# A change to a kernel

A Trainium2 kernel in raw Bass. Each change is traced through the code before it is run; then its result is given, and at the end why.

## The inputs

From the reference program:

~~~python
kernel_name = 'mk_dlrm_tower_d1_rec_r8_c0af91'
~~~

The reference program's inputs, by name, type and shape:

~~~text
dense_ctx: float32 [1024, 16]
ids: int32 [1024, 39]
tbl_0: float32 [1000, 16]
tbl_1: float32 [12500, 16]
tbl_2: float32 [1250, 16]
tbl_3: float32 [12500, 16]
tbl_4: float32 [12500, 16]
tbl_5: float32 [125000, 16]
tbl_6: float32 [1250, 16]
tbl_7: float32 [1000, 16]
tbl_8: float32 [1000, 16]
tbl_9: float32 [1250, 16]
tbl_10: float32 [12500, 16]
tbl_11: float32 [1000, 16]
tbl_12: float32 [125000, 16]
tbl_13: float32 [1000, 16]
tbl_14: float32 [12500, 16]
tbl_15: float32 [1000, 16]
tbl_16: float32 [12500, 16]
tbl_17: float32 [12500, 16]
tbl_18: float32 [12500, 16]
tbl_19: float32 [1000, 16]
tbl_20: float32 [125000, 16]
tbl_21: float32 [1250, 16]
tbl_22: float32 [12500, 16]
tbl_23: float32 [12500, 16]
tbl_24: float32 [125000, 16]
tbl_25: float32 [1250, 16]
tbl_26: float32 [12500, 16]
tbl_27: float32 [12500, 16]
tbl_28: float32 [125000, 16]
tbl_29: float32 [125000, 16]
tbl_30: float32 [12500, 16]
tbl_31: float32 [1000, 16]
tbl_32: float32 [1250, 16]
tbl_33: float32 [1250, 16]
tbl_34: float32 [12500, 16]
tbl_35: float32 [12500, 16]
tbl_36: float32 [12500, 16]
tbl_37: float32 [1250, 16]
tbl_38: float32 [12500, 16]
W_top1: float32 [272, 512]
b_top1: float32 [512]
W_top2: float32 [512, 256]
b_top2: float32 [256]
W_top3: float32 [256, 1]
L0_rec_W1: float32 [128, 39, 39]
L0_rec_b1: float32 [128]
L0_rec_W2: float32 [128, 128, 39]
L0_rec_b2: float32 [128]
~~~

## The kernel

This version passes the check below.

~~~python
from contextlib import ExitStack
import numpy as np
import concourse.bass as bass
from concourse import mybir
F32 = mybir.dt.float32
F32R = mybir.dt.float32r
I32 = mybir.dt.int32
ALU = mybir.AluOpType
ACT = mybir.ActivationFunctionType
AX = mybir.AxisListType
P = 128
B, M, D = 1024, 39, 16
S = 128
NCTX, N1, N2 = 16, 512, 256
DC = 4
CH = DC * P
TILES = B // P
CPT = D // DC
CHUNKS = TILES * CPT
CTS = CHUNKS * DC
KP = 3
EARLY = 32
ROW = D * P
Z_GROUPS = (range(0, 1), range(1, 4), range(4, 7))
NF = 7
NK = M // 2 + 1
F_ROWS = [M * min(KP, NK - KP * t) for t in range(NF)]
MB = 4
NB = -(-M // MB)
BANK_M = [range(MB * k, min(MB * k + MB, M)) for k in range(NB)]
A_BANKS = (0, 2, 4, 6, 8)
V_BANKS = tuple(k for k in range(NB) if k not in A_BANKS)
NA, NV = len(A_BANKS), len(V_BANKS)
V_BEFORE = [sum(len(BANK_M[k]) for k in V_BANKS[:i]) for i in range(NV + 1)]
VM = V_BEFORE[NV]
GB = DC * NB
MAKE_AT = (1, 4, 7, 10, 13, 16, 19)
CONTRACT_AT = (7, 10, 13, 16, 19, 22, 25)
X1_AT = 27
X1L_AT = 31
P1_AT = 34
P1_FOLD_AT = 38
LIFT_AT = (10, 15)
LIFT_COPY_AT = (12, 17)
REP_AT = 26
MERGE_AT = (22, 27, 29)
FOLD_AT = 36
BATCHES = (range(0, 4), range(4, 7))
BATCH_IN = (17, 29)
MLP_AT = (2, 4, 9, 14, 19, 24, 30, 36)
MLP_UNITS = (1, 3, 3, 3, 3, 4, 4, 2)
MLP_STEPS = len(MLP_AT)
RING = 5
P_RING = 3
E_SLOTS = 3
def pair_weights(w1):
    w1 = np.asarray(w1)
    ahead = np.zeros((P, NF, S), w1.dtype)
    back = np.zeros((P, NF, S), w1.dtype)
    for t in range(NF):
        for k in range(KP * t, min(KP * t + KP, NK)):
            for h in range(M):
                p = (k - KP * t) * M + h
                ahead[p, t] = w1[:, h, (h + k) % M]
                if k:
                    back[p, t] = w1[:, (h + k) % M, h]
    return ahead, back
def build(nc, dram, tables, out):
    with ExitStack() as ctx:
        def sb(name, shape, dt=F32):
            return ctx.enter_context(nc.sbuf_tensor(name, shape, dt))
        def ps(name, shape, dt=F32):
            return ctx.enter_context(nc.psum_tensor(name, shape, dt))
        def sem(name):
            return ctx.enter_context(nc.semaphore(name))
        w2h = sb("w2h", [P, M * S], F32R)
        w2l = sb("w2l", [P, M * S], F32R)
        w1 = sb("w1", [P, NF, S])
        wt1 = sb("wt1", [P, 3, N1])
        wt2 = sb("wt2", [P, N1 // P, N2])
        wt3 = sb("wt3", [P, N2 // P])
        bias1 = sb("bias1", [P, 1])
        b2_row = sb("b2_row", [P, S])
        biast1 = sb("biast1", [P, N1 // P])
        biast2 = sb("biast2", [P, N2 // P])
        ident_f = sb("ident_f", [P, P])
        ctx_t = sb("ctx_t", [P, B])
        idx = sb("idx", [P, TILES, M], I32)
        emb = sb("emb", [P, E_SLOTS, M * D])
        e_t = sb("e_t", [P, 5, P])
        z = sb("z", [P, 2, NF + 1, CH])
        x1h = sb("x1h", [P, 2, CH], F32R)
        x1l = sb("x1l", [P, 2, CH], F32R)
        p1acc = sb("p1acc", [P, CH])
        prod = sb("prod", [P, P_RING, NA, CH])
        tree = sb("tree", [P, 2, NA * 2 * S])
        a_sum = sb("a_sum", [P, 2, DC, S])
        acc = sb("acc", [P, 2, 2, DC, S])
        t_sum = sb("t_sum", [P, DC, S])
        p2acc = sb("p2acc", [P, DC, S])
        p1 = sb("p1", [P, B])
        p2 = sb("p2", [P, 4, S])
        p2t = sb("p2t", [P, CH])
        h1 = sb("h1", [P, N1 // P, CH])
        h2 = sb("h2", [P, N2 // P, CH])
        y = sb("y", [1, B])
        w2_f = prod[:, :, :, :].rearrange("p r a n -> p (r a n)")[:, 0:M * S]
        w1_back = tree[:, :, :].rearrange("p r n -> p (r n)")[:, 0:NF * S]
        e_rep = ps("e_rep", [P, CH])
        l1_acc = ps("l1_acc", [P, CH])
        misc = ps("misc", [P, CH])
        bank = ps("bank", [P, RING, CH])
        tail1 = [e_rep[:, 0:P], l1_acc[:, 0:P], misc[:, 0:P], bank[:, 0, 0:P]]
        tail_t, tail3 = bank[:, 1, 0:P], bank[:, 1, 0:P]
        tail2 = [bank[:, 2, 0:P], bank[:, 3, 0:P]]
        back_stage = bank[:, 3:5, :].rearrange("p r n -> p (r n)")[:, 0:NF * S]
        e_rows = [nc.dram_tensor(f"e_rows{r}", ((M + NK - 1) * ROW,), F32) for r in range(2)]
        in_idx0, in_idx, in_ident = sem("in_idx0"), sem("in_idx"), sem("in_ident")
        in_w1, in_w2, in_small = sem("in_w1"), sem("in_w2"), sem("in_small")
        in_emb = [sem(f"in_emb{s}") for s in range(E_SLOTS)]
        out_done = sem("out_done")
        in_late = [sem(f"in_late{s}") for s in range(E_SLOTS)]
        in_rep = [sem(f"in_rep{r}") for r in range(2)]
        et_stored = [sem(f"et_stored{r}") for r in range(2)]
        in_z = [[sem(f"in_z{r}_{k}") for k in range(len(Z_GROUPS))] for r in range(2)]
        back_staged, w1_summed = sem("back_staged"), sem("w1_summed")
        w2h_cast, w2_staged, w2l_made = sem("w2h_cast"), sem("w2_staged"), sem("w2l_made")
        lifted, et_ready, rep_ready = sem("lifted"), sem("et_ready"), sem("rep_ready")
        f_made, f_used = sem("f_made"), sem("f_used")
        x1_relu, x1h_done, x1l_done, l1_free = sem("x1_relu"), sem("x1h_done"), sem("x1l_done"), sem("l1_free")
        p1_done = sem("p1_done")
        bank_ready, a_free, v_step = sem("bank_ready"), sem("a_free"), sem("v_step")
        in_sum = [sem(f"in_sum{r}") for r in range(2)]
        sum3, sum2, sum1, sum0 = sem("sum3"), sem("sum2"), sem("sum1"), sem("sum0")
        sum_first = sem("sum_first")
        merge_step, p2_done = sem("merge_step"), sem("p2_done")
        mlp_mm, mlp_act = sem("mlp_mm"), sem("mlp_act")
        tail_mm, tail_act = sem("tail_mm"), sem("tail_act")
        def wait(eng, s, value):
            if value > 0:
                eng.wait_ge(s, value)
        W2_PIECES = [(CH * k, min(CH * k + CH, M * S)) for k in range(NB)]
        def gathers_before(ct):
            return min((TILES - 1) * M, -(-M * (ct + 9) // 16))
        def wait_early(eng, tile):
            eng.wait_ge(in_emb[tile % E_SLOTS], 16 * EARLY * (tile // E_SLOTS + 1))
        def wait_late(eng, tile):
            eng.wait_ge(in_late[tile % E_SLOTS], 16 * (M - EARLY) * (tile // E_SLOTS + 1))
        def v_steps(ct, i):
            return ct * VM + V_BEFORE[i]
        def wait_bank_free(eng, n):
            ct, k = divmod(n - RING, NB)
            if n < RING:
                return
            if k in A_BANKS:
                eng.wait_ge(a_free, ct * NA + A_BANKS.index(k) + 1)
            else:
                eng.wait_ge(v_step, v_steps(ct, V_BANKS.index(k) + 1))
        block = ctx.enter_context(nc.Block())
        @block.sync
        def _(sp):
            sp.dma_start(idx[:, 0, :], dram["ids"][0:P, :]).then_inc(in_idx0, 16)
            sp.dma_start(ident_f[:, :], dram["ident"]).then_inc(in_ident, 16)
            sp.dma_start(w1_back, dram["w1_back"].rearrange("p t s -> p (t s)")).then_inc(in_w1, 16)
            sp.dma_start(w1[:, :, :], dram["w1_ahead"]).then_inc(in_w1, 16)
            sp.dma_start(idx[:, 1:, :], dram["ids"][P:, :].rearrange("(t p) f -> p t f", p=P)).then_inc(in_idx, 16)
            for g in range(3):
                a, b = 13 * g * S, 13 * (g + 1) * S
                sp.dma_start(w2_f[:, a:b], dram["w2"][:, a:b]).then_inc(in_w2, 16)
            sp.dma_start(bias1[:, :], dram["b1"]).then_inc(in_small, 16)
            sp.dma_start(b2_row[:, :], dram["b2"]).then_inc(in_small, 16)
            sp.dma_start(wt1[:, 0:2, :], dram["W_top1"][0:2 * S, :].rearrange("(k p) n -> p k n", p=P)
                         ).then_inc(in_small, 16)
            sp.dma_start(wt1[0:NCTX, 2, :], dram["W_top1"][2 * S:, :]).then_inc(in_small, 16)
            sp.dma_start(ctx_t[0:NCTX, :], dram["ctx_t"]).then_inc(in_small, 16)
            sp.dma_start(wt2[:, :, :], dram["W_top2"].rearrange("(k p) n -> p k n", p=P)).then_inc(in_small, 16)
            sp.dma_start(wt3[:, :], dram["W_top3"]).then_inc(in_small, 16)
            sp.dma_start(biast1[:, :], dram["b_top1"]).then_inc(in_small, 16)
            sp.dma_start(biast2[:, :], dram["b_top2"]).then_inc(in_small, 16)
            def rows_at(tile, f, ap):
                return bass.AP(tensor=e_rows[tile % 2], offset=f * ROW, ap=ap)
            def store_rows(tile):
                r = tile % 2
                if tile >= 2:
                    for k in range(len(Z_GROUPS)):
                        sp.wait_ge(in_z[1][k], 48 * 2 * (tile - 1))
                    sp.wait_ge(in_rep[1], 48 * 2 * (tile - 1))
                sp.wait_ge(et_ready, 2 * tile + 1)
                sp.dma_start(rows_at(tile, 0, [[P, P], [8 * ROW, 4], [1, P]]), e_t[:, 0:4, :]).then_inc(et_stored[r], 16)
                sp.dma_start(rows_at(tile, M, [[P, P], [8 * ROW, 2], [1, P]]), e_t[:, 0:2, :]).then_inc(et_stored[r], 16)
                sp.dma_start(rows_at(tile, M + 16, [[P, 48], [1, P]]), e_t[0:48, 2, :]).then_inc(et_stored[r], 16)
                sp.wait_ge(et_ready, 2 * tile + 2)
                sp.dma_start(rows_at(tile, 32, [[P, 112], [1, P]]), e_t[0:112, 4, :]).then_inc(et_stored[r], 16)
            def load_shifted(f):
                tile, q = divmod(f, CPT)
                r = f % 2
                sp.wait_ge(et_stored[tile % 2], 64 * (tile // 2 + 1))
                wait(sp, f_used, NF * (f - 1))
                wait(sp, rep_ready, f - 1)
                def piece(h, t, n):
                    return bass.AP(tensor=e_rows[tile % 2], offset=(KP * t + h) * ROW + q * CH,
                                   ap=[[ROW, M], [KP * ROW, n], [1, CH]])
                for h in range(KP):
                    first = bass.AP(tensor=e_rows[tile % 2], offset=q * CH, ap=[[ROW, M], [1, CH]])
                    sp.dma_start(z[h * M:(h + 1) * M, r, NF, :], first).then_inc(in_rep[r], 16)
                for k, ts in enumerate(Z_GROUPS):
                    for h in range(KP):
                        n = sum(KP * t + h < NK for t in ts)
                        sp.dma_start(z[h * M:(h + 1) * M, r, ts[0]:ts[0] + n, :], piece(h, ts[0], n)
                                     ).then_inc(in_z[r][k], 16)
            def store(i):
                a, b = BATCHES[i][0] * P, (BATCHES[i][-1] + 1) * P
                sp.wait_ge(mlp_act, MLP_STEPS * (i + 1))
                sp.dma_start(out[a:b, :].rearrange("n o -> o n"), y[0:1, a:b]).then_inc(out_done, 16)
            for f in range(CHUNKS):
                if f % CPT == 0:
                    store_rows(f // CPT)
                load_shifted(f)
                if f == BATCH_IN[0] + 5:
                    store(0)
            store(1)
            sp.wait_ge(tail_act, 8)
            sp.dma_start(out[B - P:, :].rearrange("n o -> o n"), y[0:1, B - P:]).then_inc(out_done, 16)
            sp.wait_ge(out_done, 16 * 3)
        @block.gpsimd
        def _(pool):
            def gather(n):
                tile, f = divmod(n, M)
                if f == 0 and tile == 0:
                    pool.wait_ge(in_idx0, 16)
                if f == 0 and tile == 1:
                    pool.wait_ge(in_idx, 16)
                if f == 0 and tile >= E_SLOTS:
                    last = (tile - E_SLOTS + 1) * CPT * DC
                    pool.wait_ge(v_step, v_steps(last, 0))
                    pool.wait_ge(a_free, last * NA)
                    pool.wait_ge(lifted, (tile - E_SLOTS + 1) * 2)
                nc.gpsimd.indirect_dma_start(
                    out=emb[:, tile % E_SLOTS, f * D:(f + 1) * D], out_offset=None, in_=tables[f],
                    in_offset=bass.IndirectOffsetOnAxis(ap=idx[:, tile, f:f + 1], axis=0),
                ).then_inc((in_emb if f < EARLY else in_late)[tile % E_SLOTS], 16)
            def products(ct):
                return prod[:, ct % P_RING, :, :].rearrange("p a n -> p (a n)")
            def add_by_transfer(ct):
                pool.wait_ge(a_free, (ct + 1) * NA)
                half = 2 * NA * S
                nc.gpsimd.dma_start(products(ct)[:, 0:half], products(ct)[:, half:2 * half], accum_op=ALU.add
                                    ).then_inc(in_sum[ct % 2], 16)
            def add_first(ct):
                half = 2 * NA * S
                pool.wait_ge(a_free, (ct + 1) * NA)
                nc.gpsimd.tensor_tensor(products(ct)[:, 0:half], products(ct)[:, 0:half], products(ct)[:, half:2 * half],
                                        ALU.add).then_inc(sum_first, 1)
            def add_quarters(ct):
                n = NA * S
                if ct < CTS - 1:
                    pool.wait_ge(in_sum[ct % 2], 16 * (ct // 2 + 1))
                else:
                    pool.wait_ge(sum_first, 1)
                wait(pool, sum0, ct - 1)
                if ct == 0:
                    pool.wait_ge(w1_summed, 1)
                nc.gpsimd.tensor_tensor(tree[:, ct % 2, 0:n], products(ct)[:, 0:n], products(ct)[:, n:2 * n], ALU.add
                                        ).then_inc(sum3, 1)
            def add_inner(ct):
                pool.wait_ge(sum3, ct + 1)
                t = tree[:, ct % 2, :]
                n = NA // 2 * S
                nc.gpsimd.tensor_tensor(t[:, 0:n], t[:, 0:n], t[:, n:2 * n], ALU.add).then_inc(sum2, 1)
            def add_pair(ct):
                pool.wait_ge(sum2, ct + 1)
                t = tree[:, ct % 2, :]
                nc.gpsimd.tensor_tensor(t[:, 0:S], t[:, 0:S], t[:, S:2 * S], ALU.add).then_inc(sum1, 1)
            def add_last(ct):
                pool.wait_ge(sum1, ct + 1)
                c, j = divmod(ct, DC)
                if j == 0:
                    wait(pool, merge_step, 3 * (c - 1))
                t = tree[:, ct % 2, :]
                last = (NA - 1) * S if NA % 2 else 2 * S
                nc.gpsimd.tensor_tensor(a_sum[:, c % 2, j, :], t[:, 0:S], t[:, last:last + S], ALU.add).then_inc(sum0, 1)
            for n in range(M):
                gather(n)
            begun = M
            for ct in range(CTS):
                for n in range(begun, M + gathers_before(ct)):
                    gather(n)
                begun = max(begun, M + gathers_before(ct))
                if ct < CTS - 1:
                    add_by_transfer(ct)
                if ct:
                    add_quarters(ct - 1)
                if ct > 1:
                    add_pair(ct - 2)
                if ct:
                    add_inner(ct - 1)
                if ct > 1:
                    add_last(ct - 2)
            add_pair(CTS - 2)
            add_last(CTS - 2)
            add_first(CTS - 1)
            add_quarters(CTS - 1)
            add_inner(CTS - 1)
            add_pair(CTS - 1)
            add_last(CTS - 1)
        @block.scalar
        def _(act):
            act.wait_ge(in_w1, 32)
            nc.scalar.copy(back_stage, w1_back).then_inc(back_staged, 1)
            for k, (a, b) in enumerate(W2_PIECES):
                act.wait_ge(in_w2, 16 * 3)
                nc.scalar.copy(w2h[:, a:b], w2_f[:, a:b]).then_inc(w2h_cast, 1)
                wait(act, w2l_made, k - 2)
                nc.scalar.copy(bank[:, k % 3, 0:b - a], w2_f[:, a:b]).then_inc(w2_staged, 1)
            act.wait_ge(in_small, 16 * 9)
            def copy_lifted(tile, half):
                act.wait_ge(lifted, 2 * tile + half + 1)
                if tile and not half:
                    act.wait_ge(et_stored[(tile - 1) % 2], 64 * ((tile - 1) // 2 + 1))
                if half:
                    nc.scalar.copy(e_t[0:112, 4, :], misc[0:112, 0:P]).then_inc(et_ready, 1)
                else:
                    nc.scalar.copy(e_t[:, 0:4, :], misc[:, :].rearrange("p (k n) -> p k n", k=4)).then_inc(et_ready, 1)
            def copy_rep(f):
                act.wait_ge(in_rep[f % 2], 48 * (f // 2 + 1))
                wait(act, f_made, NF * f)
                nc.scalar.copy(e_rep[0:KP * M, :], z[0:KP * M, f % 2, NF, :]).then_inc(rep_ready, 1)
            def end_layer1(f):
                act.wait_ge(f_used, NF * (f + 1))
                nc.scalar.activation(l1_acc[:, :], l1_acc[:, :], ACT.Relu, bias=bias1[:, 0:1]).then_inc(x1_relu, 1)
                act.wait_ge(x1_relu, f + 1)
                wait(act, bank_ready, (f - 1) * GB)
                nc.scalar.copy(x1h[:, f % 2, :], l1_acc[:, :]).then_inc(x1h_done, 1)
            def scale_bank(ct, i):
                k, tile, d = A_BANKS[i], ct // (CPT * DC), ct % D
                act.wait_ge(bank_ready, ct * NB + k + 1)
                if i == 0:
                    wait(act, sum3, ct - P_RING + 1)
                    wait_early(act, tile)
                    wait_late(act, tile)
                for n, m in enumerate(BANK_M[k]):
                    last = nc.scalar.activation(prod[:, ct % P_RING, i, n * S:(n + 1) * S],
                                                bank[:, (ct * NB + k) % RING, n * S:(n + 1) * S], ACT.Copy,
                                                scale=emb[:, tile % E_SLOTS, m * D + d:m * D + d + 1])
                last.then_inc(a_free, 1)
            def mlp(i, step):
                tiles = BATCHES[i]
                n = P * len(tiles)
                act.wait_ge(mlp_mm, MLP_STEPS * i + step + 1)
                if step == 0:
                    nc.scalar.copy(p2t[:, 0:n], misc[:, 0:n]).then_inc(mlp_act, 1)
                elif step < 5:
                    nc.scalar.activation(h1[:, step - 1, 0:n], misc[:, 0:n], ACT.Relu, bias=biast1[:, step - 1:step]
                                         ).then_inc(mlp_act, 1)
                elif step < 7:
                    nc.scalar.activation(h2[:, step - 5, 0:n], misc[:, 0:n], ACT.Relu, bias=biast2[:, step - 5:step - 4]
                                         ).then_inc(mlp_act, 1)
                else:
                    a = tiles[0] * P
                    nc.scalar.copy(y[0:1, a:a + n], misc[0:1, 0:n]).then_inc(mlp_act, 1)
            def mlp_tail():
                act.wait_ge(tail_mm, 1)
                nc.scalar.copy(p2t[:, 0:P], tail_t).then_inc(tail_act, 1)
                for o in range(4):
                    act.wait_ge(tail_mm, 2 + o)
                    nc.scalar.activation(h1[:, o, 0:P], tail1[o], ACT.Relu, bias=biast1[:, o:o + 1]
                                         ).then_inc(tail_act, 1)
                for o in range(2):
                    act.wait_ge(tail_mm, 6 + o)
                    nc.scalar.activation(h2[:, o, 0:P], tail2[o], ACT.Relu, bias=biast2[:, o:o + 1]
                                         ).then_inc(tail_act, 1)
                act.wait_ge(tail_mm, 8)
                nc.scalar.copy(y[0:1, B - P:], tail3[0:1, :]).then_inc(tail_act, 1)
            copy_lifted(0, 0)
            copy_lifted(0, 1)
            copy_rep(0)
            for c in range(-1, CHUNKS):
                f = c + 1
                for g in range(GB):
                    if f < CHUNKS and g == X1_AT:
                        end_layer1(f)
                    if c >= 0 and c % CPT == 2 and c // CPT + 1 < TILES and g in LIFT_COPY_AT:
                        copy_lifted(c // CPT + 1, LIFT_COPY_AT.index(g))
                    if f + 1 < CHUNKS and g == REP_AT:
                        copy_rep(f + 1)
                    if c in BATCH_IN:
                        for step in range(MLP_STEPS):
                            if g == MLP_AT[step] + MLP_UNITS[step]:
                                mlp(BATCH_IN.index(c), step)
                    if c >= 0 and g % NB in A_BANKS:
                        scale_bank(c * DC + g // NB, A_BANKS.index(g % NB))
            mlp_tail()
        @block.vector
        def _(dve):
            dve.wait_ge(back_staged, 1)
            nc.vector.tensor_tensor(w1[:, :, :].rearrange("p t s -> p (t s)"),
                                    w1[:, :, :].rearrange("p t s -> p (t s)"), back_stage, ALU.add
                                    ).then_inc(w1_summed, 1)
            for k, (a, b) in enumerate(W2_PIECES):
                dve.wait_ge(w2_staged, k + 1)
                nc.vector.tensor_tensor(w2l[:, a:b], bank[:, k % 3, 0:b - a], w2h[:, a:b].bitcast(F32), ALU.subtract
                                        ).then_inc(w2l_made, 1)
            def make_f(f, t):
                rows = F_ROWS[t]
                dve.wait_ge(rep_ready, f + 1)
                for k, ts in enumerate(Z_GROUPS):
                    if t == ts[0]:
                        dve.wait_ge(in_z[f % 2][k], 48 * (f // 2 + 1))
                nc.vector.tensor_tensor(z[0:rows, f % 2, t, :], e_rep[0:rows, :], z[0:rows, f % 2, t, :], ALU.mult
                                        ).then_inc(f_made, 1)
            def make_x1l(f):
                dve.wait_ge(x1h_done, f + 1)
                nc.vector.tensor_tensor(x1l[:, f % 2, :], l1_acc[:, :], x1h[:, f % 2, :].bitcast(F32), ALU.subtract
                                        ).then_inc(x1l_done, 1)
            def sum_p1(f):
                tile, q = divmod(f, CPT)
                if q == 0:
                    wait(dve, p1_done, tile)
                    nc.vector.tensor_copy(p1acc[:, :], l1_acc[:, :]).then_inc(l1_free, 1)
                    return
                dve.wait_ge(l1_free, f)
                nc.vector.tensor_tensor(p1acc[:, :], p1acc[:, :], l1_acc[:, :], ALU.add).then_inc(l1_free, 1)
            def fold_p1(tile):
                dve.wait_ge(l1_free, CPT * (tile + 1))
                nc.vector.tensor_reduce(p1[:, tile * P:(tile + 1) * P], p1acc[:, :].rearrange("p (d b) -> p b d", d=DC),
                                        AX.X, ALU.add).then_inc(p1_done, 1)
            def scale_add_bank(ct, i):
                k, tile, d = V_BANKS[i], ct // (CPT * DC), ct % D
                c, j = divmod(ct, DC)
                dve.wait_ge(bank_ready, ct * NB + k + 1)
                if i == 0:
                    wait(dve, merge_step, 3 * (c - 1))
                    wait_early(dve, tile)
                    wait_late(dve, tile)
                for n, m in enumerate(BANK_M[k]):
                    step = V_BEFORE[i] + n
                    src = bank[:, (ct * NB + k) % RING, n * S:(n + 1) * S]
                    scale = emb[:, tile % E_SLOTS, m * D + d:m * D + d + 1]
                    dst = acc[:, c % 2, step % 2, j, :]
                    if step >= 2:
                        dve.wait_ge(v_step, ct * VM + step - 1)
                    if step == 1:
                        nc.vector.tensor_scalar(dst, src, scale, None, ALU.mult).then_inc(v_step, 1)
                    else:
                        nc.vector.scalar_tensor_tensor(dst, src, scale, dst if step else b2_row[:, :],
                                                       ALU.mult, ALU.add).then_inc(v_step, 1)
            def merge(c, n, a=0, b=DC, first=0):
                tile, q = divmod(c, CPT)
                step = 3 * c + first
                wait(dve, merge_step, step + n)
                if n == 0:
                    dve.wait_ge(v_step, v_steps(4 * c + b, 0))
                    nc.vector.tensor_tensor(t_sum[:, a:b, :], acc[:, c % 2, 0, a:b, :], acc[:, c % 2, 1, a:b, :], ALU.add
                                            ).then_inc(merge_step, 1)
                if n == 1:
                    dve.wait_ge(sum0, 4 * c + b)
                    nc.vector.tensor_tensor(t_sum[:, a:b, :], t_sum[:, a:b, :], a_sum[:, c % 2, a:b, :], ALU.add
                                            ).then_inc(merge_step, 1)
                if n == 2 and q == 0:
                    wait(dve, p2_done, tile)
                    nc.vector.tensor_scalar(p2acc[:, a:b, :], t_sum[:, a:b, :], 0.0, None, ALU.max
                                            ).then_inc(merge_step, 1)
                if n == 2 and q > 0:
                    nc.vector.scalar_tensor_tensor(p2acc[:, a:b, :], t_sum[:, a:b, :], 0.0, p2acc[:, a:b, :],
                                                   ALU.max, ALU.add).then_inc(merge_step, 1)
            def fold_p2(tile):
                dve.wait_ge(merge_step, 3 * CPT * (tile + 1) + (3 if tile == TILES - 1 else 0))
                if tile == BATCHES[1][0]:
                    dve.wait_ge(mlp_mm, 1)
                if tile == TILES - 1:
                    dve.wait_ge(mlp_mm, MLP_STEPS + 1)
                nc.vector.tensor_reduce(p2[:, tile % 4, :], p2acc[:, :, :].rearrange("p c s -> p s c"), AX.X, ALU.add
                                        ).then_inc(p2_done, 1)
            dve.wait_ge(in_small, 16 * 9)
            for c in range(-1, CHUNKS):
                f = c + 1
                for g in range(GB):
                    if c >= 0 and g % NB in V_BANKS:
                        scale_add_bank(c * DC + g // NB, V_BANKS.index(g % NB))
                    if f < CHUNKS and g in MAKE_AT:
                        make_f(f, MAKE_AT.index(g))
                    if f < CHUNKS and g == X1L_AT:
                        make_x1l(f)
                    if f < CHUNKS and g == P1_AT:
                        sum_p1(f)
                    if f < CHUNKS and f % CPT == CPT - 1 and g == P1_FOLD_AT:
                        fold_p1(f // CPT)
                    if c >= 1 and g in MERGE_AT:
                        merge(c - 1, MERGE_AT.index(g))
                    if c >= CPT and c % CPT == 0 and g == FOLD_AT:
                        fold_p2(c // CPT - 1)
            for n in range(3):
                merge(CHUNKS - 1, n, 0, DC - 1)
            for n in range(3):
                merge(CHUNKS - 1, n, DC - 1, DC, 3)
            fold_p2(TILES - 1)
        @block.tensor
        def _(pe):
            pe.wait_ge(in_ident, 16)
            def lift(tile, half):
                slot = tile % E_SLOTS
                if half:
                    wait_late(pe, tile)
                    pe.wait_ge(et_ready, 2 * tile + 1)
                    nc.tensor.transpose(misc[0:112, 0:P], emb[:, slot, 4 * P:], ident_f[:, :]).then_inc(lifted, 1)
                    return
                wait_early(pe, tile)
                wait(pe, et_ready, 2 * tile)
                wait(pe, mlp_act, MLP_STEPS * sum(c < CPT * tile - 2 for c in BATCH_IN))
                for k in range(4):
                    last = nc.tensor.transpose(misc[:, k * P:(k + 1) * P], emb[:, slot, k * P:(k + 1) * P],
                                               ident_f[:, :])
                last.then_inc(lifted, 1)
            def contract(f, t):
                rows = F_ROWS[t]
                pe.wait_ge(f_made, NF * f + t + 1)
                if t == 0:
                    pe.wait_ge(w1_summed, 1)
                    wait(pe, l1_free, f)
                    wait(pe, x1l_done, f)
                nc.tensor.matmul(l1_acc[:, :], w1[0:rows, t, :], z[0:rows, f % 2, t, :],
                                 start=(t == 0), stop=(t == NF - 1)).then_inc(f_used, 1)
            def layer2_bank(c, j, k):
                ct = c * DC + j
                if j == 0 and k == 0:
                    if c == 0:
                        pe.wait_ge(w2l_made, NB)
                    pe.wait_ge(x1l_done, c + 1)
                n = ct * NB + k
                wait_bank_free(pe, n)
                out_bank = bank[:, n % RING, :]
                a, b = W2_PIECES[k]
                xh, xl = x1h[:, c % 2, j * P:(j + 1) * P], x1l[:, c % 2, j * P:(j + 1) * P]
                ops = [(xh, w2h), (xh, w2l), (xl, w2h)] if k % 2 == 0 else [(xl, w2h), (xh, w2h), (xh, w2l)]
                for n, (x, w) in enumerate(ops):
                    last = nc.tensor.matmul(out_bank[:, 0:b - a], x, w[:, a:b], start=(n == 0), stop=(n == 2))
                last.then_inc(bank_ready, 1)
            def mlp_unit(i, step, unit):
                tiles = BATCHES[i]
                a, n = tiles[0] * P, P * len(tiles)
                if unit == 0:
                    wait(pe, mlp_act, MLP_STEPS * i + step)
                if step == 0:
                    pe.wait_ge(et_ready, 2 * (BATCH_IN[i] // CPT + 1))
                    pe.wait_ge(p2_done, tiles[-1] + 1)
                    pe.wait_ge(in_small, 16 * 9)
                    for k in range(len(tiles)):
                        last = nc.tensor.transpose(misc[:, k * P:(k + 1) * P], p2[:, k, :], ident_f[:, :])
                elif step < 5:
                    o = step - 1
                    w, x = [(wt1[:, 0, :], p1[:, a:a + n]), (wt1[:, 1, :], p2t[:, 0:n]),
                            (wt1[0:NCTX, 2, :], ctx_t[0:NCTX, a:a + n])][unit]
                    if unit == 0:
                        pe.wait_ge(p1_done, tiles[-1] + 1)
                    last = nc.tensor.matmul(misc[:, 0:n], w[:, o * P:(o + 1) * P], x, start=(unit == 0), stop=(unit == 2))
                elif step < 7:
                    o = step - 5
                    last = nc.tensor.matmul(misc[:, 0:n], wt2[:, unit, o * P:(o + 1) * P], h1[:, unit, 0:n],
                                            start=(unit == 0), stop=(unit == 3))
                else:
                    last = nc.tensor.matmul(misc[0:1, 0:n], wt3[:, unit:unit + 1], h2[:, unit, 0:n],
                                            start=(unit == 0), stop=(unit == 1))
                if unit == MLP_UNITS[step] - 1:
                    last.then_inc(mlp_mm, 1)
            def mlp_tail():
                a = B - P
                pe.wait_ge(p1_done, TILES)
                pe.wait_ge(mlp_act, 2 * MLP_STEPS)
                pe.wait_ge(l1_free, CHUNKS)
                pe.wait_ge(f_made, NF * CHUNKS)
                for n in range(CTS * NB, CTS * NB + RING):
                    wait_bank_free(pe, n)
                for o in range(4):
                    nc.tensor.matmul(tail1[o], wt1[0:NCTX, 2, o * P:(o + 1) * P], ctx_t[0:NCTX, a:], start=True, stop=False)
                    nc.tensor.matmul(tail1[o], wt1[:, 0, o * P:(o + 1) * P], p1[:, a:], start=False, stop=False)
                pe.wait_ge(p2_done, TILES)
                nc.tensor.transpose(tail_t, p2[:, 3, :], ident_f[:, :]).then_inc(tail_mm, 1)
                pe.wait_ge(tail_act, 1)
                for o in range(4):
                    nc.tensor.matmul(tail1[o], wt1[:, 1, o * P:(o + 1) * P], p2t[:, 0:P], start=False, stop=True
                                     ).then_inc(tail_mm, 1)
                for k in range(N1 // P):
                    pe.wait_ge(tail_act, 2 + k)
                    for o in range(N2 // P):
                        last = nc.tensor.matmul(tail2[o], wt2[:, k, o * P:(o + 1) * P], h1[:, k, 0:P],
                                                start=(k == 0), stop=(k == 3))
                        if k == 3:
                            last.then_inc(tail_mm, 1)
                for k in range(N2 // P):
                    pe.wait_ge(tail_act, 6 + k)
                    last = nc.tensor.matmul(tail3[0:1, :], wt3[:, k:k + 1], h2[:, k, 0:P], start=(k == 0), stop=(k == 1))
                last.then_inc(tail_mm, 1)
            lift(0, 0)
            lift(0, 1)
            for c in range(-1, CHUNKS):
                f = c + 1
                for g in range(GB):
                    if c >= 0 and c % CPT == 2 and c // CPT + 1 < TILES and g in LIFT_AT:
                        lift(c // CPT + 1, LIFT_AT.index(g))
                    if f < CHUNKS and g in CONTRACT_AT:
                        contract(f, CONTRACT_AT.index(g))
                    if c in BATCH_IN:
                        for step in range(MLP_STEPS):
                            if MLP_AT[step] <= g < MLP_AT[step] + MLP_UNITS[step]:
                                mlp_unit(BATCH_IN.index(c), step, g - MLP_AT[step])
                    if c >= 0:
                        layer2_bank(c, g // NB, g % NB)
            mlp_tail()
def kernel(**inputs):
    from concourse import bacc
    from concourse.bass_utils import run_bass_kernel_spmd
    nc = bacc.Bacc("TRN2", target_bir_lowering=False, num_devices=1)
    arrays = {}
    def load(name, a):
        a = np.ascontiguousarray(a)
        arrays[name] = a
        return nc.dram_tensor(name, a.shape, mybir.dt.from_np(a.dtype), kind="ExternalInput").ap()
    def columns(a):
        return np.asarray(a).reshape(-1, P).T
    ahead, back = pair_weights(inputs["L0_rec_W1"])
    dram = {
        "ids": load("ids", inputs["ids"]),
        "ident": load("ident_const", np.eye(P, dtype=np.float32)),
        "w1_ahead": load("w1_ahead", ahead),
        "w1_back": load("w1_back", back),
        "w2": load("w2_by_h", np.asarray(inputs["L0_rec_W2"]).transpose(1, 2, 0).reshape(S, M * S)),
        "ctx_t": load("ctx_transposed", np.asarray(inputs["dense_ctx"]).T),
        "W_top1": load("w_top1", inputs["W_top1"]),
        "W_top2": load("w_top2", inputs["W_top2"]),
        "W_top3": load("w_top3", columns(inputs["W_top3"])),
        "b1": load("cin_b1", columns(inputs["L0_rec_b1"])),
        "b2": load("cin_b2", np.broadcast_to(np.asarray(inputs["L0_rec_b2"]), (P, S))),
        "b_top1": load("mlp_b1", columns(inputs["b_top1"])),
        "b_top2": load("mlp_b2", columns(inputs["b_top2"])),
    }
    tables = [load(f"tbl_{f}", inputs[f"tbl_{f}"]) for f in range(M)]
    out = nc.dram_tensor("y_out", (B, 1), F32, kind="ExternalOutput").ap()
    build(nc, dram, tables, out)
    result = run_bass_kernel_spmd(nc, [arrays], core_ids=[0])
    return result.results[0]["y_out"]
~~~

## The check

Each version is built for the chip and then run in the instruction-level simulator with its race detector on. The run must end, and the outputs must be finite and agree with the reference within bounds. A version can fail by a data race, a semaphore race, a deadlock, NaN or inf, wrong values, a read of memory that it has not written, or a refusal by the build. The simulator fills memory that was never written with NaN and refuses most reads of bytes that still belong to an earlier tile. The race detector takes semaphore waits and drains, with what follows from them, as order. Queue order serves between TensorE's matmuls and transposes, except in the row-tile case below; on another engine it does not order a compute instruction's write after an earlier compute instruction's read, whatever the distance. It also counts as data races, when nothing orders them, two engines on one PSUM bank and 32-partition quadrant, reads included; two matmuls from different row tiles of one tiling mode into one bank and quadrant; and two Pool instructions in which different Q7 cores both read or both write the same 16 partitions, the cores being counted from each operand's start partition. A wait on an engine's compute instruction covers its earlier compute instructions. Most reads of SBUF or PSUM bytes last written under another tensor's name are refused, padding included.

## Change 1, to the kernel above

~~~diff
--- before.py
+++ after.py
@@ -53,6 +53,10 @@
 RING = 5
 P_RING = 3
 E_SLOTS = 3
+SPREAD = 3
+WARM_FROM = 26
+WARM_EACH = 3
+WARM_X1 = 8
 def pair_weights(w1):
     w1 = np.asarray(w1)
     ahead = np.zeros((P, NF, S), w1.dtype)
@@ -65,6 +69,14 @@
                 if k:
                     back[p, t] = w1[:, (h + k) % M, h]
     return ahead, back
+def spread_rows():
+    sel = np.zeros((M, SPREAD + 1, KP * M), np.float32)
+    for s in range(SPREAD + 1):
+        for k in range(KP):
+            for h in range(M):
+                f = h if s == 0 else (h + KP * (s - 1) + k) % M
+                sel[f, s, k * M + h] = 1.0
+    return sel
 def build(nc, dram, tables, out):
     with ExitStack() as ctx:
         def sb(name, shape, dt=F32):
@@ -84,6 +96,7 @@
         biast1 = sb("biast1", [P, N1 // P])
         biast2 = sb("biast2", [P, N2 // P])
         ident_f = sb("ident_f", [P, P])
+        sel = sb("sel", [M, SPREAD + 1, KP * M])
         ctx_t = sb("ctx_t", [P, B])
         idx = sb("idx", [P, TILES, M], I32)
         emb = sb("emb", [P, E_SLOTS, M * D])
@@ -125,6 +138,7 @@
         in_z = [[sem(f"in_z{r}_{k}") for k in range(len(Z_GROUPS))] for r in range(2)]
         back_staged, w1_summed = sem("back_staged"), sem("w1_summed")
         w2h_cast, w2_staged, w2l_made = sem("w2h_cast"), sem("w2_staged"), sem("w2l_made")
+        in_sel, d0_turned, d0_ready, spread = sem("in_sel"), sem("d0_turned"), sem("d0_ready"), sem("spread")
         lifted, et_ready, rep_ready = sem("lifted"), sem("et_ready"), sem("rep_ready")
         f_made, f_used = sem("f_made"), sem("f_used")
         x1_relu, x1h_done, x1l_done, l1_free = sem("x1_relu"), sem("x1h_done"), sem("x1l_done"), sem("l1_free")
@@ -167,6 +181,7 @@
             for g in range(3):
                 a, b = 13 * g * S, 13 * (g + 1) * S
                 sp.dma_start(w2_f[:, a:b], dram["w2"][:, a:b]).then_inc(in_w2, 16)
+            sp.dma_start(sel[:, :, :], dram["sel"]).then_inc(in_sel, 16)
             sp.dma_start(bias1[:, :], dram["b1"]).then_inc(in_small, 16)
             sp.dma_start(b2_row[:, :], dram["b2"]).then_inc(in_small, 16)
             sp.dma_start(wt1[:, 0:2, :], dram["W_top1"][0:2 * S, :].rearrange("(k p) n -> p k n", p=P)
@@ -200,11 +215,12 @@
                 def piece(h, t, n):
                     return bass.AP(tensor=e_rows[tile % 2], offset=(KP * t + h) * ROW + q * CH,
                                    ap=[[ROW, M], [KP * ROW, n], [1, CH]])
-                for h in range(KP):
+                for h in range(KP if f else 0):
                     first = bass.AP(tensor=e_rows[tile % 2], offset=q * CH, ap=[[ROW, M], [1, CH]])
                     sp.dma_start(z[h * M:(h + 1) * M, r, NF, :], first).then_inc(in_rep[r], 16)
                 for k, ts in enumerate(Z_GROUPS):
-                    for h in range(KP):
+                    ts = [t for t in ts if f or t >= SPREAD]
+                    for h in range(KP if ts else 0):
                         n = sum(KP * t + h < NK for t in ts)
                         sp.dma_start(z[h * M:(h + 1) * M, r, ts[0]:ts[0] + n, :], piece(h, ts[0], n)
                                      ).then_inc(in_z[r][k], 16)
@@ -322,7 +338,7 @@
                 else:
                     nc.scalar.copy(e_t[:, 0:4, :], misc[:, :].rearrange("p (k n) -> p k n", k=4)).then_inc(et_ready, 1)
             def copy_rep(f):
-                act.wait_ge(in_rep[f % 2], 48 * (f // 2 + 1))
+                act.wait_ge(in_rep[f % 2], 48 * (f // 2 + f % 2))
                 wait(act, f_made, NF * f)
                 nc.scalar.copy(e_rep[0:KP * M, :], z[0:KP * M, f % 2, NF, :]).then_inc(rep_ready, 1)
             def end_layer1(f):
@@ -373,7 +389,8 @@
                 nc.scalar.copy(y[0:1, B - P:], tail3[0:1, :]).then_inc(tail_act, 1)
             copy_lifted(0, 0)
             copy_lifted(0, 1)
-            copy_rep(0)
+            act.wait_ge(d0_turned, 1)
+            nc.scalar.copy(z[0:M, 0, NF, :], bank[0:M, SPREAD, :]).then_inc(d0_ready, 1)
             for c in range(-1, CHUNKS):
                 f = c + 1
                 for g in range(GB):
@@ -403,9 +420,15 @@
             def make_f(f, t):
                 rows = F_ROWS[t]
                 dve.wait_ge(rep_ready, f + 1)
+                if f == 0 and t < SPREAD:
+                    dve.wait_ge(spread, t + 1)
+                    nc.vector.tensor_tensor(z[0:rows, 0, t, :], e_rep[0:rows, :], bank[0:rows, t, :], ALU.mult
+                                            ).then_inc(f_made, 1)
+                    return
                 for k, ts in enumerate(Z_GROUPS):
-                    if t == ts[0]:
-                        dve.wait_ge(in_z[f % 2][k], 48 * (f // 2 + 1))
+                    if t == ts[0] or (f == 0 and t == SPREAD and t in ts):
+                        loads = f // 2 + (0 if f % 2 == 0 and k == 0 else 1)
+                        dve.wait_ge(in_z[f % 2][k], 48 * loads)
                 nc.vector.tensor_tensor(z[0:rows, f % 2, t, :], e_rep[0:rows, :], z[0:rows, f % 2, t, :], ALU.mult
                                         ).then_inc(f_made, 1)
             def make_x1l(f):
@@ -590,8 +613,32 @@
                     pe.wait_ge(tail_act, 6 + k)
                     last = nc.tensor.matmul(tail3[0:1, :], wt3[:, k:k + 1], h2[:, k, 0:P], start=(k == 0), stop=(k == 1))
                 last.then_inc(tail_mm, 1)
+            def warm(n):
+                for _ in range(n):
+                    nc.tensor.matmul(bank[:, 4, :], w2h[:, 0:P], w2h[:, 0:CH], start=True, stop=True)
+            def spread_first():
+                for d in range(DC):
+                    turned = emb[:, 0, :].rearrange("p (f d) -> p d f", d=D)[:, d, :]
+                    last = nc.tensor.transpose(bank[0:M, SPREAD, d * P:(d + 1) * P], turned, ident_f[:, :])
+                last.then_inc(d0_turned, 1)
+                pe.wait_ge(in_sel, 16)
+                pe.wait_ge(d0_ready, 1)
+                nc.tensor.matmul(e_rep[0:KP * M, :], sel[:, 0, :], z[0:M, 0, NF, :], start=True, stop=True
+                                 ).then_inc(rep_ready, 1)
+                for t in range(SPREAD):
+                    nc.tensor.matmul(bank[0:KP * M, t, :], sel[:, t + 1, :], z[0:M, 0, NF, :], start=True, stop=True
+                                     ).then_inc(spread, 1)
+            pe.wait_ge(w2l_made, NB)
+            pe.wait_ge(w1_summed, 1)
+            for n in range(WARM_FROM, EARLY):
+                pe.wait_ge(in_emb[0], 16 * n)
+                warm(WARM_EACH)
             lift(0, 0)
+            for n in range(M - EARLY):
+                wait(pe, in_late[0], 16 * n)
+                warm(WARM_EACH)
             lift(0, 1)
+            spread_first()
             for c in range(-1, CHUNKS):
                 f = c + 1
                 for g in range(GB):
@@ -599,6 +646,8 @@
                         lift(c // CPT + 1, LIFT_AT.index(g))
                     if f < CHUNKS and g in CONTRACT_AT:
                         contract(f, CONTRACT_AT.index(g))
+                        if f == 0 and g == CONTRACT_AT[-1]:
+                            warm(WARM_X1)
                     if c in BATCH_IN:
                         for step in range(MLP_STEPS):
                             if MLP_AT[step] <= g < MLP_AT[step] + MLP_UNITS[step]:
@@ -621,6 +670,7 @@
     dram = {
         "ids": load("ids", inputs["ids"]),
         "ident": load("ident_const", np.eye(P, dtype=np.float32)),
+        "sel": load("spread_const", spread_rows()),
         "w1_ahead": load("w1_ahead", ahead),
         "w1_back": load("w1_back", back),
         "w2": load("w2_by_h", np.asarray(inputs["L0_rec_W2"]).transpose(1, 2, 0).reshape(S, M * S)),
~~~

### Trace

1. The hunks, in order.
 - Constants `SPREAD = 3`, `WARM_*`, and host function `spread_rows`, giving `sel` of shape 39 x 4 x 117.
 - New SBUF tensor `sel`; new semaphores `in_sel`, `d0_turned`, `d0_ready`, `spread`.
 - SP loads `sel`; for f=0 it skips the repeat rows and every z tile with t below 3.
 - `copy_rep` gets a new `in_rep` count.
 - ACT replaces `copy_rep(0)` with a copy from `bank[0:M, SPREAD, :]` into `z[0:M, 0, NF, :]`.
 - DVE `make_f` for f=0, t<3 multiplies `e_rep` by `bank[0:rows, t, :]`; its `in_z` counts change.
 - PE gains `warm`, `spread_first`, waits at intermediate counts of `in_emb[0]` and `in_late[0]`, and eight warm matmuls after `contract(0, 6)`.
 - The host adds `dram["sel"]`.

2. Selection matrix. For s=0, output row k*39+h selects field h, three copies of the fields. For s=t+1 it selects (h+3t+k)%39. The replaced load read e_rows row 3t+k+h, and `store_rows` repeats rows 0.. from row 39, so the modulo agrees. t=0,1,2 each have `F_ROWS` = 117, equal to the sel width. The values match what was loaded.

3. Space. `sel` adds 4*117*4 = 1872 bytes per partition. The largest tensors are w2h and w2l (39936 together), z (32768) and prod (30720), and the whole total is about 197,000 bytes against roughly 212,992. It fits. No PSUM tensor is added.

4. Load counts. For f=0, group `range(0,1)` becomes empty: no DMA. Group `range(1,4)` becomes [3]: three DMAs, 48. Group `range(4,7)` is unchanged. So `in_z[0][0]` runs one load behind. `loads = f // 2 + (0 if f % 2 == 0 and k == 0 else 1)`: f=2, k=0 waits 48, k=1 waits 96; f=1 waits 48; f=30, k=0 waits 720, its fifteenth load. For `in_rep`, f=1 gives 48, f=2 gives 48, f=30 gives 15 loads, f=31 gives 16. Make_f(0,3) waits group 1 by the added condition. The counts close.

5. Is z reused too early? `load_shifted(2)` waits `f_used` 7 and `rep_ready` 1. `f_used` 7 comes from a PE matmul after the spread matmuls, so it covers their reads of `z[0:M, 0, NF, :]`; the ACT write precedes them by `pe.wait_ge(d0_ready, 1)`. Closed.

6. `rep_ready` now has two incrementing engines. PE gives the first. ACT's `copy_rep(1)` first waits `f_made` 7, which DVE reaches only after `dve.wait_ge(rep_ready, f + 1)`. The increments are ordered, and the same wait orders ACT's e_rep write after DVE's reads.

7. PSUM banks at start. The w2 staging uses ring slots 0 to 2 and `back_stage` slots 3 and 4. `pe.wait_ge(w2l_made, NB)` and `pe.wait_ge(w1_summed, 1)` precede warm and spread writes. w2h is written before w2_staged on ACT, so w2l_made covers it for warm. Layer 2 overwrites slots 0 to 3 only after `x1l_done` 1, which follows DVE's make_f reads, and after `d0_ready`. Warm's slot 4 has only PE users then. Row tiles all start at row 0. No bank conflict.

8. Deadlock? PE now waits for w2l_made before lifting. That chain is SP loads, ACT copies and DVE subtractions, none needing PE. The first 39 gathers need only `in_idx0`. `d0_turned`, `d0_ready`, `rep_ready` form a line with no cycle.

9. Transposes in `spread_first`: `turned` is [128, 39] with step 16, output [39, 128] fp32 in slot 3, four of them filling 512 columns, one bank. The emb bytes are complete, since lift(0,0) waits early and lift(0,1) late in full. Matmul operands lie in SBUF, 39 rows on both sides. Legal.

10. Operands of the new DVE multiply: `nc.vector.tensor_tensor(z[0:rows, 0, t, :], e_rep[0:rows, :], bank[0:rows, t, :], ALU.mult`. Both e_rep and bank are PSUM. The Trainium skill's PSUM page allows at most one tensor input from PSUM per VectorE instruction; the second reads as zeros with no error on trn2. Every other tensor_tensor here takes at most one (where one is PSUM, the other is x1h, w2h, z, w1 or p1acc, in SBUF). So make_f(0, 0..2) would write zeros on the chip, dropping shifts 0 to 8 from the first chunk of tile 0 and spoiling layer 1 for it. Whether the build or the simulator enforces that rule is not settled by the code.

11. Intermediate waits: `for n in range(WARM_FROM, EARLY): pe.wait_ge(in_emb[0], 16 * n)`. Pool issues 32 gathers for tile 0 that all add 16 to `in_emb[0]`, with no wait between them. The first wait is for 416, the last for 496, while the total is 512. Could different increments meet 416? The DMA page says each of up to 16 engines posts its own +1, that engines finish independently, and that two DMAs in flight on one semaphore can let a later one's early increments fill an earlier one's count. So 416 can be met by parts of gathers 27 to 32, not by the first 26 alone.

12. Does anything downstream excuse this? Warm reads only w2h and writes slot 4, so no data depends on the count, and lift(0,0) waits for the full 512. The data are safe, but the check counts a wait that different increments can meet as a fault in itself.

13. The second loop repeats it: n=1..6 wait `in_late[0]` at 16 to 96 while seven gathers aim at 112; n=0 is skipped by `wait`. By contrast, the other DMA waits take a full set: `in_w2` 48 before every piece, `in_small` 144, `et_stored` 64, `in_z` one semaphore per group and parity, `in_emb` and `in_late` split apart.

14. Later gathers into slot 0 (tile 3) come after waits on v_step and a_free, long after PE passed these waits, so the ambiguity lies within tile 0.

15. Weighing. Two faults stand. The partial-count waits are met at the start of the run, before lift(0,0), on every schedule; the two-PSUM multiply comes later and would show as wrong values, unless the build refuses it. The forecast is a semaphore race on `in_emb[0]` at the warm loop first, with wrong values or a refusal from the multiply as the next likely outcome.

Verdict before the run: it fails with a semaphore race (chance of passing: 12 in 100).

### Result

The version was refused by the build.

~~~text
AssertionError: tensor_tensor: in0 and in1 cannot both be in PSUM; an instruction reads at most one non-scalar input from PSUM (copy one to SBUF first)
  line 688, in kernel: build(nc, dram, tables, out)
  line 410, in build: @block.vector
  line 504, in _: make_f(f, MAKE_AT.index(g))
  line 425, in make_f: nc.vector.tensor_tensor(z[0:rows, 0, t, :], e_rep[0:rows, :], bank[0:rows, t, :], ALU.mult
~~~

## Trying a fix

Step 10 found this: `make_f(0, 0)` to `make_f(0, 2)` give `tensor_tensor` `e_rep` and `bank`, the message's in0 and in1 both in PSUM. One needs an SBUF copy. Steps 11 and 13 found the partial counts 416 to 496 and 16 to 96; full counts must replace them.

~~~diff
--- before.py
+++ after.py
@@ -140,4 +140,6 @@
         w2h_cast, w2_staged, w2l_made = sem("w2h_cast"), sem("w2_staged"), sem("w2l_made")
         in_sel, d0_turned, d0_ready, spread = sem("in_sel"), sem("d0_turned"), sem("d0_ready"), sem("spread")
+        spread_kept = sem("spread_kept")
+        landed = [sem(f"landed{n}") for n in range(M - WARM_FROM)]
         lifted, et_ready, rep_ready = sem("lifted"), sem("et_ready"), sem("rep_ready")
         f_made, f_used = sem("f_made"), sem("f_used")
@@ -158,7 +160,9 @@
             return min((TILES - 1) * M, -(-M * (ct + 9) // 16))
         def wait_early(eng, tile):
-            eng.wait_ge(in_emb[tile % E_SLOTS], 16 * EARLY * (tile // E_SLOTS + 1))
+            apart = 0 if tile % E_SLOTS else EARLY - WARM_FROM
+            eng.wait_ge(in_emb[tile % E_SLOTS], 16 * (EARLY * (tile // E_SLOTS + 1) - apart))
         def wait_late(eng, tile):
-            eng.wait_ge(in_late[tile % E_SLOTS], 16 * (M - EARLY) * (tile // E_SLOTS + 1))
+            loads = tile // E_SLOTS + (1 if tile % E_SLOTS else 0)
+            wait(eng, in_late[tile % E_SLOTS], 16 * (M - EARLY) * loads)
         def v_steps(ct, i):
             return ct * VM + V_BEFORE[i]
@@ -255,5 +259,6 @@
                     out=emb[:, tile % E_SLOTS, f * D:(f + 1) * D], out_offset=None, in_=tables[f],
                     in_offset=bass.IndirectOffsetOnAxis(ap=idx[:, tile, f:f + 1], axis=0),
-                ).then_inc((in_emb if f < EARLY else in_late)[tile % E_SLOTS], 16)
+                ).then_inc(landed[f - WARM_FROM] if tile == 0 and f >= WARM_FROM else
+                           (in_emb if f < EARLY else in_late)[tile % E_SLOTS], 16)
             def products(ct):
                 return prod[:, ct % P_RING, :, :].rearrange("p a n -> p (a n)")
@@ -423,5 +428,7 @@
                 if f == 0 and t < SPREAD:
                     dve.wait_ge(spread, t + 1)
-                    nc.vector.tensor_tensor(z[0:rows, 0, t, :], e_rep[0:rows, :], bank[0:rows, t, :], ALU.mult
+                    nc.vector.tensor_copy(z[0:rows, 0, t, :], bank[0:rows, t, :]).then_inc(spread_kept, 1)
+                    dve.wait_ge(spread_kept, t + 1)
+                    nc.vector.tensor_tensor(z[0:rows, 0, t, :], e_rep[0:rows, :], z[0:rows, 0, t, :], ALU.mult
                                             ).then_inc(f_made, 1)
                     return
@@ -631,11 +638,12 @@
             pe.wait_ge(w2l_made, NB)
             pe.wait_ge(w1_summed, 1)
+            wait_early(pe, 0)
             for n in range(WARM_FROM, EARLY):
-                pe.wait_ge(in_emb[0], 16 * n)
                 warm(WARM_EACH)
+                pe.wait_ge(landed[n - WARM_FROM], 16)
             lift(0, 0)
-            for n in range(M - EARLY):
-                wait(pe, in_late[0], 16 * n)
+            for n in range(EARLY, M):
                 warm(WARM_EACH)
+                pe.wait_ge(landed[n - WARM_FROM], 16)
             lift(0, 1)
             spread_first()
~~~

Each new multiply reads one PSUM operand, and `spread_kept` orders the copy before it. Thirteen `landed` semaphores each belong to one gather, so every warm wait is for a full 16. The risk is the count shift: `in_emb[0]` holds 416 for tile 0 and 928 for tile 3, and `in_late[0]` starts at tile 3. ACT and DVE get the thirteen gathers' order through `bank_ready`. The counts close, but faults behind the build refusal remain possible. Chance of passing: 83 in 100.

The patched version passed the check.

The pass confirms the SBUF copy and the `landed` counts together; neither hunk was tested alone, and nothing ran on a chip. The patch cures the fault, at the price of three DVE copies, each waited for. One SBUF copy of `e_rep` could serve all three multiplies. The forecast's "every warm wait is for a full 16" holds for the `landed` waits and leaves out `wait_early(pe, 0)`, which stands before the first `warm` and waits for 416, the full count of 26 gathers.

## Why change 1 failed

A VectorE instruction may take at most one tensor input from PSUM. The assertion states this, and the Trainium skill's PSUM page gives the same limit. Before the change every one of these multiplies paired `e_rep` with `z`, which lies in SBUF. The assertion fires while the vector block is traced, so no wait of the failing version was ever simulated.

On a chip. The build refuses this version, so no program exists and nothing reaches a chip.

The trace in hindsight. Step 10 found the real cause, quoted the line and cited the rule, then left its enforcement open with "is not settled by the code". Step 15 ranked it below the semaphore waits as something that "comes later".

What was assumed without checking is the order of stages. The check's own text says that each version is built first and lists a refusal by the build as a failure, so an illegal operand that the build refuses shows before any wait is simulated.

The semaphore race of steps 11 to 15 was never put to a run. The reasoning about the counts follows the DMA page: the increments of the later gathers are ordered neither after the wait nor after the increments it counted. The patched version replaces those waits with full counts, so its pass neither shows nor refutes the race.

Step 12 says that the check counts a wait that different increments can meet as a fault in itself. The check's text names only a semaphore race, and such a wait is one only where the order just described is missing. Step 15 also places the partial-count waits before `lift(0, 0)`, though those on `in_late[0]` come after it.

The space total holds on recount: about 197,000 bytes.

To carry over. When a change swaps a VectorE input for a PSUM tensor, check where the other tensor input lives; two in PSUM are refused by the build, which comes before any race that a run could show.
